# A change to a kernel

A Trainium2 kernel in raw Bass. Each change is traced through the code before it is run; then its result is given, and at the end why.

## The inputs

From the reference program:

~~~python
kernel_name = 'mk_gnn_resnorm_d4_gnn_r64_8df693'
~~~

The reference program's inputs, by name, type and shape:

~~~text
x: float32 [100000, 64]
src: int32 [25000]
dst: int32 [25000]
edge_attr_16: float32 [25000, 16]
edge_weight: float32 [25000]
L0_gnn_W1: float32 [64, 80]
L0_gnn_W2: float32 [64, 64]
L0_gnn_attn: float32 [128]
L0_gnn_bias: float32 [64]
L1_gnn_W_phys: float32 [64, 64]
L1_gnn_W_neur: float32 [64, 64]
L1_gnn_att_w: float32 [128]
L1_gnn_channel_fusion: float32 []
L1_gnn_mlp_w1: float32 [128, 64]
L1_gnn_mlp_b1: float32 [128]
L1_gnn_mlp_w2: float32 [64, 128]
L1_gnn_mlp_b2: float32 [64]
L1_gnn_ln1_g: float32 [64]
L1_gnn_ln1_b: float32 [64]
L1_gnn_ln2_g: float32 [64]
L1_gnn_ln2_b: float32 [64]
L2_gnn_W: float32 [64, 64]
L2_gnn_b: float32 [64]
~~~

## The kernel

This version passes the check below. Parts that the changes do not touch are left out, as marked.

~~~python
import concourse.bass as bass
from concourse import mybir
from contextlib import ExitStack
fp32 = mybir.dt.float32
fp16 = mybir.dt.float16
i32 = mybir.dt.int32
ALU = mybir.AluOpType
ACT = mybir.ActivationFunctionType
AX = mybir.AxisListType
def gnn_resnorm_kernel(nc, x, src, dst, edge_attr, edge_weight, W1, W2, attn, bias0, W_phys, W_neur, att_w,
                       fusion, mlp_w1, mlp_b1, mlp_w2, mlp_b2, ln1_g, ln1_b, ln2_g, ln2_b, L2_W, L2_b, out):
    N, D = x.shape
    E, DE = edge_attr.shape
    HID = mlp_w1.shape[0]
    P = 125
    TC = E // P
    GC = 8
    NGR = TC // GC
    Q = GC // 2
    EW = Q * P
    NB = 1024
    NBLK = -(-N // NB)
    R = 16
    NT = P * R
    NTILE = N // NT
    K = 2
    HB = 782
    HH = HB // 2
    EPS = 1e-5
    NEG = -1e30
    SKIP = 1 << 22
    agg0 = nc.dram_tensor("agg0", (N, D), fp32).ap()
    x2tab = nc.dram_tensor("x2tab", (N, D), fp32).ap()
    acc2 = nc.dram_tensor("acc2", (N, K * D), fp32).ap()
    acc3 = nc.dram_tensor("acc3", (N, K * D), fp32).ap()
    distab = nc.dram_tensor("distab", (128 * HB,), fp32).ap()
# ... lines 37 to 39 left out
    with ctx:
        def sb(name, shape, dt=fp32):
            return ctx.enter_context(nc.sbuf_tensor(name, shape, dt))
# ... lines 43 to 61 left out
        LANES = range(2)
        def lane(name, cols):
            return [sb(f"{name}{l}", [128, cols]) for l in LANES]
# ... lines 65 to 72 left out
        ps = ctx.enter_context(nc.psum_tensor("ps", [128, 8 * 512], fp32))
        def bank(j, n=1):
            return ps[:, 512 * j:512 * (j + n)]
# ... lines 76 to 84 left out
        def in_ag(cols):
            at_[0] += cols
            return agf[:, at_[0] - cols:at_[0]]
# ... lines 88 to 99 left out
        xsf = xsn[:, :, :].rearrange("p t d -> p (t d)")
        xt_ = [0]
        def in_xsn(cols):
            xt_[0] += cols
            return xsf[:, xt_[0] - cols:xt_[0]]
        xrow = [in_xsn(GC * D) for _ in LANES]
        zrow = [in_xsn(GC * D) for _ in LANES]
        g_a = [in_xsn(GC * K * D) for _ in LANES]
        zs = [in_xsn(GC * D) for _ in LANES]
        same_src = [in_xsn(GC * P) for _ in LANES]
        dup = [in_xsn(GC * P) for _ in LANES]
        LOADED = 16 * (2 * 7 + 2 + 2 * 5 + 2 * 5 + 3 + 3 + 4)
        names = {}
        HEAD = 1
        LANED = ("blk_xo", "blk_st", "blk_t1",  "s1_msg", "ln_t", "e2_idx", "e2_kept",  "rows0_used",
                 "onehot_used", "l_act", "l_out")
        HEADED = ("scores_out", "d1_kept", *(f"{name}{l}" for name in LANED for l in LANES))
        def S(name):
            if name not in names:
                names[name] = ctx.enter_context(nc.semaphore(name))
            return names[name]
        def col(v):
            return vec[:, v:v + 1]
        def grp(a, g):
            return a[:, bass.ds(g * GC, GC)]
        def xg(g):
            return xdt[:, bass.ds(g * EW, EW)]
        def xsg(g):
            return xsf[0:P, bass.ds(g * (GC * D), GC * D)]
        def bc(a, d):
            return a.unsqueeze(2).broadcast_to((a.shape[0], a.shape[1], d))
        def t3(a, c=GC):
            return a.rearrange("p (c d) -> p c d", c=c)
        block = ctx.enter_context(nc.Block())
        def groups(eng, body):
            with eng.Fori(0, NGR // 2) as i:
                body(0, i, 2 * i)
                body(1, i, 2 * i + 1)
            body(0, NGR // 2, NGR - 1)
        def group_pairs(eng, *steps):
            with eng.Fori(0, NGR // 2) as i:
                both(*(s(eng, l, i, 2 * i + l) for s in steps for l in LANES))
            both(*(s(eng, 0, NGR // 2, NGR - 1) for s in steps))
        def of_parity(par):
            return (NGR + 1 - par) // 2
        def moved(loop, par, i):
            return 16 * GC * ((0, 2, 3, 4, 5)[loop - 1] * of_parity(par) + (2 if loop == 1 else 1) * i)
        def added(loop, par, i):
            return 16 * (TC // (2 * K) + (GC // K) * ((loop - 4) * of_parity(par) + i))
        def both(*programs):
            at = [next(p) for p in programs]
            while any(a is not None for a in at):
                j = min((j for j in range(len(at)) if at[j] is not None), key=lambda j: at[j])
                at[j] = next(programs[j], None)
        assert NBLK == 2 * (2 * NGR - 1)
        def turn(loop, g):
            return loop * (NGR - 1) + g
        def row(loop, g, l):
            if loop == 1 and isinstance(g, int) and g == NGR - 1 and l == 1:
                return N - NB
            return (2 * turn(loop, g) + l) * NB
        def groups_and_blocks(eng, loop, edges, dense):
            def body(par, i, g):
                if loop == 0 and isinstance(g, int):
                    both(edges(eng, par, i, g))
                else:
                    both(*(dense(eng, l, turn(loop, g)) for l in LANES), edges(eng, par, i, g))
            groups(eng, body)
        def mlp_pe(pe, h, l, n, c, w, w4, pl, bg):
            yield h + 1
            pe.wait_ge(S(f"mlp_h{l}"), n + 1)
            nc.tensor.matmul(bg[:, 0:w], wt[0:64, W1T, :], b_h[l][0:64, 0:w], start=True, stop=True)
            nc.tensor.matmul(bg[:, 512:512 + w], wt[64:128, W1T, :], b_h[l][64:128, 0:w], start=True,
                             stop=True).then_inc(S(f"mlp_m1{l}"), 1)
            nc.tensor.matmul(pl[0][:, 0:w], blk_c[:, :], b_h[l][:, 0:w], start=True, stop=False)
            yield h + 3
            pe.wait_ge(S(f"mlp_gelu{l}"), n + 1)
            nc.tensor.matmul(pl[0][:, 0:w], w2p[:, 0, :], b_gl[l][:, 0:w], start=False, stop=False)
            nc.tensor.matmul(pl[0][:, 0:w], w2p[:, 1, :], b_gl[l][:, 512:512 + w], start=False,
                             stop=True).then_inc(S(f"mlp_m2{l}"), 1)
            yield h + 5
            pe.wait_ge(S(f"squares{l}"), c + 1)
            nc.tensor.matmul(pl[2][:, 0:w], blk_j[:, :], b_s[l][:, 0:w], start=True,
                             stop=True).then_inc(S(f"means{l}"), 1)
            yield h + 8
            pe.wait_ge(S(f"mlp_t{l}"), n + 1)
            nc.tensor.matmul(pl[1][:, 0:w], wt[:, DG2, :], b_h[l][:, 0:w], start=True,
                             stop=True).then_inc(S(f"mlp_d{l}"), 1)
            yield h + 11
            pe.wait_ge(S(f"squares{l}"), c + 2)
            nc.tensor.matmul(pl[2][:, 0:w], blk_j[:, :], b_s[l][:, 0:w], start=True,
                             stop=True).then_inc(S(f"means{l}"), 1)
            yield h + 14
            pe.wait_ge(S(f"mlp_x2{l}"), n + 1)
            for q in range(4):
                last_t = nc.tensor.transpose(pl[0][0:w4, 128 * q:128 * q + 128], b_h[l][:, w4 * q:w4 * q + w4], ident[:, :])
            last_t.then_inc(S(f"mlp_t9{l}"), 1)
        def mlp_act(act, h, l, n, c, w, pl, bg, stored=None):
            yield h + 2
            act.wait_ge(S(f"mlp_m1{l}"), n + 1)
            if stored is not None:
                act.wait_ge(S(f"blk_st{l}"), HEAD + stored)
            nc.scalar.activation(b_gl[l][:, :].rearrange("p (b f) -> p b f", b=2)[:, :, 0:w],
                                 bg.rearrange("p (b f) -> p b f", b=2)[:, :, 0:w], ACT.Gelu,
# ... lines 204 to 218 left out
        def mlp_dve(dve, h, l, n, c, w, pl, x1):
            yield h + 7
            dve.wait_ge(S(f"rstds{l}"), c + 1)
            nc.vector.scalar_tensor_tensor(b_h[l][:, 0:w], pl[0][:, 0:w], col(CR), b_s[l][:, 0:w], ALU.add,
                                           ALU.mult).then_inc(S(f"mlp_t{l}"), 1)
            yield h + 9
            dve.wait_ge(S(f"mlp_d{l}"), n + 1)
            nc.vector.scalar_tensor_tensor(b_h[l][:, 0:w], pl[1][:, 0:w], col(CT), x1, ALU.add,
                                           ALU.add).then_inc(S(f"mlp_v{l}"), 1)
            yield h + 13
            dve.wait_ge(S(f"rstds{l}"), c + 2)
            nc.vector.tensor_tensor(b_h[l][:, 0:w], b_h[l][:, 0:w], b_s[l][:, 0:w], ALU.mult).then_inc(S(f"mlp_x2{l}"), 1)
        def dense_pe(pe, l, n):
            yield 0
            pe.wait_ge(S(f"blk_in{l}"), 16 * (n + 1))
            pe.wait_ge(S(f"blk_xo{l}"), HEAD + n)
            for q in range(4):
                last_t = nc.tensor.transpose(psD[l][0][:, 128 * q:128 * q + 128], xin[l][:, 128 * q:128 * q + 128], ident[:, :])
            last_t.then_inc(S(f"blk_t1{l}"), 1)
            yield 2
            pe.wait_ge(S(f"blk_u{l}"), n + 1)
# ... lines 240 to 261 left out
        def dense_dve(dve, l, n):
            yield 1
            dve.wait_ge(S(f"blk_t1{l}"), HEAD + n + 1)
            nc.vector.tensor_scalar(b_h[l][:, :], psD[l][0][:, :], col(B0), None, ALU.add).then_inc(S(f"blk_u{l}"), 1)
            yield 6
            dve.wait_ge(S(f"rstds{l}"), 4 * n + 1)
# ... lines 268 to 274 left out
            dve.wait_ge(S(f"mlp_t9{l}"), n + 1)
            dve.wait_ge(S(f"blk_st{l}"), HEAD + 16 * n)
            nc.vector.tensor_tensor(g_x[l].rearrange("p (t d) -> p t d", d=D), psD[l][0].rearrange("p (t d) -> p t d", d=D),
                                    b2_row[:, :].unsqueeze(1).broadcast_to((128, 8, D)), ALU.add).then_inc(S(f"blk_xo{l}"), 1)
        g_x = [b_gl[l][:, 512:1024] for l in LANES]
        def dense_load(sp, l, n, row):
            sp.wait_ge(S(f"blk_t1{l}"), HEAD + n)
            sp.dma_start(xin[l][:, :], x[bass.ds(row, NB), :].rearrange("(p t) d -> p (t d)", p=128)).then_inc(
                S(f"blk_in{l}"), 16)
        def dense_store(sp, l, n, row):
            sp.wait_ge(S(f"blk_xo{l}"), HEAD + n + 1)
            sp.dma_start(x2tab[bass.ds(row, NB), :].rearrange("(p t) d -> p (t d)", p=128), g_x[l]).then_inc(
                S(f"blk_st{l}"), 16)
        def end_phase(eng, k):
            eng.drain().then_inc(S("phase"), 1)
            eng.wait_ge(S("phase"), 3 * k)
        def scores0_pe(pe, par, i, g):
            yield 0
# ... lines 293 to 317 left out
        def scores0_act(act, par, i, g):
            yield 2
            act.wait_ge(S("edge_t"), g + 1)
            nc.scalar.activation(e_a[:, 0:EW], psE[0][:, 0:EW], ACT.Identity).then_inc(S("edge_a"), 1)
            yield 5
            act.wait_ge(S("s0_ea_ps"), g + 1)
            nc.scalar.activation(e_b[:, 0:P], psE[0][:, 0:P], ACT.Identity).then_inc(S("s0_ea"), 1)
            yield 8
            act.wait_ge(S("s0_f_ps"), g + 1)
            nc.scalar.activation(e_a[:, 0:EW], psE[1][:, 0:EW], ACT.Identity).then_inc(S("s0_fs"), 1)
# ... lines 328 to 344 left out
        def carries_pe(pe, k, n):
            pe.wait_ge(S("seg_ends"), k)
            nc.tensor.transpose(psA[0][0:n, 0:P], edge_col[:, 0:n], ident[0:P, 0:P]).then_inc(S("seg_rows_ps"), 1)
            pe.wait_ge(S("seg_rows"), k)
            src_rows = rows[0:n, 0:P] if k % 2 == 1 else rows[0:n, 1:P + 1]
            nc.tensor.transpose(psB[0][0:P, 0:n], src_rows, ident[0:n, 0:n]).then_inc(S("seg_carry_ps"), 1)
        def carries_dve(dve, k, n, flags, start, op0, op1):
            dve.wait_ge(S("seg_rows_ps"), k)
            if k % 2 == 1:
                nc.vector.memset(rows[0:n, 0:1], start)
                o, a, b = rows[0:n, 1:P + 1], row_flags[0:n, flags, :], psA[0][0:n, 0:P]
            else:
                nc.vector.memset(rows[0:n, P:P + 1], start)
                o, a, b = rows[0:n, 0:P][:, ::-1], row_flags[0:n, flags, ::-1], psA[0][0:n, 0:P][:, ::-1]
            nc.vector.tensor_tensor_scan(o, a, b, start, op0, op1).then_inc(S("seg_rows"), 1)
            dve.wait_ge(S("seg_carry_ps"), k)
            nc.vector.tensor_copy(carry[:, 0:n], psB[0][0:P, 0:n]).then_inc(S("seg_carry"), 1)
            dve.wait_ge(S("seg_carry"), k)
        def softmax_dve(dve, m, step):
            k = 6 * m
            def own(ins):
                step[0] += 1
                ins.then_inc(S("seg_step"), 1)
                dve.wait_ge(S("seg_step"), step[0])
            def scan(o, a, b, init, op0, op1, back):
                f = (lambda v: v[:, ::-1]) if back else (lambda v: v)
                own(nc.vector.tensor_tensor_scan(f(o), f(a), f(b), init, op0, op1))
# ... lines 372 to 392 left out
        def softmax_act(act, m):
            act.wait_ge(S("seg_x"), m + 1)
            nc.scalar.activation(score[:, :], sm2[:, :], ACT.Exp).then_inc(S("seg_exp"), 1)
        def sums_dve(dve, m, step):
            k = 6 * m
            def own(ins):
                step[0] += 1
                ins.then_inc(S("seg_step"), 1)
                dve.wait_ge(S("seg_step"), step[0])
            own(nc.vector.tensor_tensor(ag[0:P, :, :], xsn[0:P, :, :].rearrange("p t d -> p d t"),
                                        sm1[:, :].unsqueeze(1).broadcast_to((P, D, TC)), ALU.mult))
            def scan_all(flags, back):
                def scan(a, f):
                    nc.vector.tensor_tensor_scan(a, f, a, 0.0, ALU.mult, ALU.add)
                if back:
                    for d in range(D):
                        scan(ag[0:P, d, ::-1], flags[:, ::-1])
                else:
                    U = 8
                    with dve.Fori(0, D // U) as i:
                        for u in range(U):
                            scan(ag[0:P, bass.ds(i * U + u, 1), :].rearrange("p o t -> p (o t)"), flags[:, :])
                own(dve.drain())
            def add_carry(run):
                U = 8
                with dve.Fori(0, D // U) as i:
                    for u in range(U):
                        a = ag[0:P, bass.ds(i * U + u, 1), :].rearrange("p o t -> p (o t)")
                        nc.vector.scalar_tensor_tensor(a, run[:, :], carry[:, bass.ds(i * U + u, 1)], a, ALU.mult, ALU.add)
                own(dve.drain())
# ... lines 423 to 434 left out
        def x1_pe(pe, at, s, a_ready, n, c, xsrc, w, agg, sq, c_ps, j_ps, j_free=None):
            yield at[0]
            pe.wait_ge(*a_ready)
            nc.tensor.matmul(c_ps[:, 0:EW], blk_c[:, :], xsrc, start=True, stop=False)
            nc.tensor.matmul(c_ps[:, 0:EW], w, agg, start=False, stop=True).then_inc(S(f"ln_c{s}"), 1)
            yield at[2]
            pe.wait_ge(S(f"squares{s}"), c + 1)
            if j_free is not None:
                pe.wait_ge(*j_free)
            nc.tensor.matmul(j_ps[:, 0:EW], blk_j[:, :], sq, start=True, stop=True).then_inc(S(f"means{s}"), 1)
        def x1_act(act, at, s, n, c, bias, sq, c_ps, j_ps):
            yield at[1]
            act.wait_ge(S(f"ln_c{s}"), n + 1)
            nc.scalar.activation(sq, c_ps[:, 0:EW], ACT.Square, bias=bias).then_inc(S(f"squares{s}"), 1)
            yield at[3]
            act.wait_ge(S(f"means{s}"), c + 1)
            nc.scalar.activation(sq, j_ps[:, 0:EW], ACT.Abs_reciprocal_sqrt, bias=col(EPSV)).then_inc(S(f"rstds{s}"), 1)
        AT2 = (6, 8, 10, 12)
        ATL = (3, 4, 5, 6)
# ... lines 454 to 467 left out
        def dst1_act(act, par, i, g):
            yield 4
            act.wait_ge(S("edge_t"), NGR + g + 1)
            nc.scalar.activation(e_a[:, 0:EW], psE[0][:, 0:EW], ACT.Identity).then_inc(S("edge_a"), 1)
            yield from x1_act(act, AT2, "_e", g, g, col(CB0), e_b[:, 0:EW], psE[1], psE[0])
            yield 16
            act.wait_ge(S("edge_x"), NGR + g + 1)
            nc.scalar.activation(xg(g), e_c[:, 0:EW], ACT.Identity).then_inc(S("d1_kept"), 1)
# ... lines 476 to 490 left out
        NDENSE = 2 * NGR - 1
        def lane_count(l, loop, i):
            return 4 * NDENSE + {3: i, 4: of_parity(l) + 3 * i, 5: 4 * of_parity(l) + i}[loop]
        def src1_pe(pe, l, i, g):
            A, B, G, H = psL[l]
# ... lines 496 to 512 left out
        def src1_act(act, l, i, g):
            A, B, G, H = psL[l]
            yield 2
            act.wait_ge(S(f"ln_t{l}"), HEAD + i + 1)
            nc.scalar.activation(b_x1[l][:, 0:EW], A[:, 0:EW], ACT.Identity)
            nc.scalar.activation(b_gl[l][:, 0:EW], B[:, 0:EW], ACT.Identity).then_inc(S(f"ln_at{l}"), 1)
            yield from x1_act(act, ATL, l, i, lane_count(l, 3, i), col(CB0), b_s[l][:, 0:EW], B, G)
        def src1_dve(dve, l, i, g):
            A, B, G, H = psL[l]
# ... lines 522 to 538 left out
        def unique_pe(pe, l, n):
            pe.wait_ge(S(f"msg_sf{l}"), n + 1)
            for k in range(GC):
                o = psL_GH[l][0:P, 512 * (k // 4) + P * (k % 4):512 * (k // 4) + P * (k % 4) + P]
                last_b = nc.tensor.matmul(o, sf[l][:, k:k + 1].broadcast_to((P, P)), ident[0:P, 0:P], start=True, stop=True)
            last_b.then_inc(S(f"msg_src_ps{l}"), 1)
        def summed_pe(pe, l, n, o):
            pe.wait_ge(S(f"msg_same{l}"), n + 1)
            pe.wait_ge(S(f"msg_zs{l}"), n + 1)
            for k in range(GC):
                last_z = nc.tensor.matmul(o[0:P, D * k:D * k + D], same_src[l][0:P, P * k:P * k + P],
                                          zs[l][0:P, D * k:D * k + D], start=True, stop=True)
            last_z.then_inc(S(f"msg_z_ps{l}"), 1)
        def same_dve(dve, l, n):
            dve.wait_ge(S(f"msg_src_ps{l}"), n + 1)
            for b in range(2):
                last_m = nc.vector.tensor_tensor(t3(same_src[l][0:P, 4 * P * b:4 * P * b + 4 * P], 4),
                                                 t3(psL_GH[l][0:P, 512 * b:512 * b + 4 * P], 4),
                                                 bc(sf[l][:, 4 * b:4 * b + 4], P), ALU.is_equal)
            last_m.then_inc(S(f"msg_same{l}"), 1)
        def dst2_pe(pe, l, i, g):
            A, B, G, H = psL[l]
# ... lines 561 to 565 left out
            for q in range(Q):
                last_t = nc.tensor.transpose(A[:, P * q:P * q + P], g_s[l][0:P, 128 * q:128 * q + 128], ident[0:P, 0:P])
            last_t.then_inc(S(f"ln_t{l}"), 1)
            yield from x1_pe(pe, ATL, l, (S(f"ln_at{l}"), n + 1), n, c, xg(g), blk_c[:, :], b_gl[l][:, 0:EW], b_s[l][:, 0:EW], B, G,
                             (S(f"msg_same{l}"), i + 1))
# ... lines 571 to 579 left out
        def dst2_act(act, l, i, g):
            A, B, G, H = psL[l]
            n, c = of_parity(l) + i, lane_count(l, 4, i)
            yield 2
            act.wait_ge(S(f"ln_t{l}"), HEAD + n + 1)
            nc.scalar.activation(b_gl[l][:, 0:EW], A[:, 0:EW], ACT.Gelu).then_inc(S(f"ln_at{l}"), 1)
            yield 4
# ... lines 587 to 594 left out
            act.wait_ge(S(f"mlp_x2{l}"), NDENSE + i + 1)
            nc.scalar.activation(xg(g), b_h[l][:, 0:EW], ACT.Identity).then_inc(S(f"e2_kept{l}"), 1)
        def dst2_dve(dve, l, i, g):
            A, B, G, H = psL[l]
            n, c = of_parity(l) + i, lane_count(l, 4, i)
            yield 0
            dve.wait_ge(S(f"e2_idx{l}"), HEAD + 4 * i)
            nc.vector.tensor_copy(sf[l][:, :], grp(src_i, g)).then_inc(S(f"msg_sf{l}"), 1)
            dve.wait_ge(S(f"ln_t{l}"), HEAD + n)
            nc.vector.tensor_copy(t3(g_s[l][0:P, :]), ag[0:P, :, bass.ds(g * GC, GC)].rearrange("p d t -> p t d")).then_inc(
                S(f"ln_rows{l}"), 1)
# ... lines 606 to 609 left out
            nc.vector.tensor_tensor(t3(dup[l][0:P, :]), t3(same_src[l][0:P, :]),
                                    low[0:P, 0:P].unsqueeze(1).broadcast_to((P, GC, P)), ALU.mult).then_inc(S(f"e2_idx{l}"), 1)
            yield 6
            dve.wait_ge(S(f"e2_idx{l}"), HEAD + 4 * i + 1)
            nc.vector.tensor_reduce(cnt[l][:, :], t3(dup[l][0:P, :]), AX.X, ALU.add).then_inc(S(f"e2_idx{l}"), 1)
            yield 7
            dve.wait_ge(S(f"rstds{l}"), c + 1)
            dve.wait_ge(S(f"e2_kept{l}"), HEAD + i)
            nc.vector.scalar_tensor_tensor(b_h[l][:, 0:EW], B[:, 0:EW], col(G1), b_s[l][:, 0:EW], ALU.mult,
                                           ALU.mult).then_inc(S(f"mlp_h{l}"), 1)
# ... lines 620 to 628 left out
            yield 23
            dve.wait_ge(S(f"e2_idx{l}"), HEAD + 4 * i + 2)
            nc.vector.tensor_scalar(cnt[l][:, :], cnt[l][:, :], 1.0, float(SKIP), ALU.min, ALU.mult)
            nc.vector.scalar_tensor_tensor(sf[l][:, :], sf[l][:, :], float(K), chain_of[:, :], ALU.mult, ALU.add).then_inc(
                S(f"e2_idx{l}"), 1)
            dve.wait_ge(S(f"e2_idx{l}"), HEAD + 4 * i + 3)
            for c in range(K):
                dve.wait_ge(S(f"added{c}{l}"), added(4, l, i))
            nc.vector.tensor_tensor(grp(acc_i, g), cnt[l][:, :], sf[l][:, :], ALU.add)
            nc.vector.tensor_tensor(ix_b[l][:, :], cnt[l][:, :], sf[l][:, :], ALU.add).then_inc(S(f"e2_idx{l}"), 1)
            yield 25
            dve.wait_ge(S(f"msg_z_ps{l}"), i + 1)
            nc.vector.tensor_copy(zrow[l][0:P, :], A[0:P, :]).then_inc(S(f"msg_zrow{l}"), 1)
        def dst3_pe(pe, l, i, g):
            A, B, G, H = psL[l]
# ... lines 644 to 648 left out
            for q in range(Q):
                last_t = nc.tensor.transpose(A[:, P * q:P * q + P], xin[l][0:P, 128 * q:128 * q + 128], ident[0:P, 0:P])
            last_t.then_inc(S(f"ln_t{l}"), 1)
            yield from x1_pe(pe, ATL, l, (S(f"ln_at{l}"), n + 1), n, c, xg(g), blk_c[:, :], b_x1[l][:, 0:EW], b_s[l][:, 0:EW], B, G,
                             (S(f"msg_same{l}"), of_parity(l) + i + 1))
            yield 8
            pe.wait_ge(S(f"ln_x{l}"), of_parity(l) + i + 1)
            for q in range(Q):
                last_t = nc.tensor.transpose(A[0:P, 128 * q:128 * q + 128], b_h[l][:, P * q:P * q + P], ident[:, :])
# ... lines 658 to 660 left out
        def dst3_act(act, l, i, g):
            A, B, G, H = psL[l]
            n, c = 2 * of_parity(l) + i, lane_count(l, 5, i)
            yield 2
            act.wait_ge(S(f"ln_t{l}"), HEAD + n + 1)
            nc.scalar.activation(b_x1[l][:, 0:EW], A[:, 0:EW], ACT.Identity).then_inc(S(f"ln_at{l}"), 1)
            yield from x1_act(act, ATL, l, n, c, col(C2), b_s[l][:, 0:EW], B, G)
        def dst3_dve(dve, l, i, g):
            A, B, G, H = psL[l]
# ... lines 670 to 675 left out
            nc.vector.tensor_copy(ix_a[l][:, :], grp(dst_i, g + 2)).then_inc(S(f"idx{l}"), 1)
            dve.wait_ge(S(f"part{l}"), of_parity(l) + i + 1)
            nc.vector.tensor_tensor(t3(xin[l][0:P, :]), t3(b_gl[l][0:P, 0:512]), bc(grp(dis, g), D), ALU.mult).then_inc(
                S(f"ln_rows{l}"), 1)
# ... lines 680 to 686 left out
            dve.wait_ge(S(f"rows_ps{l}"), n + 1)
            nc.vector.tensor_tensor(t3(zs[l][0:P, :]), t3(A[0:P, :]), bc(grp(ew, g), D), ALU.mult).then_inc(S(f"msg_zs{l}"), 1)
            yield 11
            dve.wait_ge(S(f"msg_z_ps{l}"), m + 1)
            for c in range(K):
                dve.wait_ge(S(f"added{c}{l}"), added(5, l, i))
            nc.vector.tensor_copy(ix_b[l][:, :], grp(acc_i, g))
            nc.vector.tensor_copy(zrow[l][0:P, :], B[0:P, :]).then_inc(S(f"msg_zrow{l}"), 1)
        at_[0] = 0
        f_x2 = [[in_ag(R * D) for _ in range(2)] for _ in LANES]
        f_a2 = [[in_ag(R * K * D) for _ in range(2)] for _ in LANES]
        f_dis = [[in_ag(R) for _ in range(2)] for _ in LANES]
        f_out = [in_xsn(R * D) for _ in LANES]
        f_u = [in_xsn(R * D), xsf[:, 0:R * D]]
        l_st = [in_ag(R * 6) for _ in LANES]
        l_m, l_d, l_v, l_rs, l_nb = ([in_ag(R) for _ in LANES] for _ in range(5))
        assert NTILE == 2 * NGR
        def t3r(a):
            return a.rearrange("p (r d) -> p r d", r=R)
        def by_rows(table, row):
            return table[bass.ds(row, NT), :].rearrange("(p r) d -> p (r d)", p=P)
        def variance_dve(dve, l, n, u):
            def own(k, ins):
                ins.then_inc(S(f"l_step{l}"), 1)
                dve.wait_ge(S(f"l_step{l}"), n + k)
            for r in range(R):
                st = nc.vector.bn_stats(l_st[l][0:P, 6 * r:6 * r + 6], u[0:P, D * r:D * r + D])
            own(1, st)
            s = l_st[l][0:P, :].rearrange("p (r c) -> p r c", c=6)
            me, ve, mo, vo = s[:, :, 1], s[:, :, 2], s[:, :, 4], s[:, :, 5]
            nc.vector.tensor_tensor(l_m[l][0:P, :], me, mo, ALU.add)
            nc.vector.tensor_tensor(l_v[l][0:P, :], ve, vo, ALU.add)
            own(2, nc.vector.tensor_tensor(l_d[l][0:P, :], me, mo, ALU.subtract))
            own(3, nc.vector.scalar_tensor_tensor(l_d[l][0:P, :], l_d[l][0:P, :], 0.25, l_d[l][0:P, :], ALU.mult, ALU.mult))
            nc.vector.scalar_tensor_tensor(l_v[l][0:P, :], l_v[l][0:P, :], 1.0 / D, l_d[l][0:P, :], ALU.mult,
                                           ALU.add).then_inc(S(f"l_stats{l}"), 1)
        def shift_dve(dve, l):
            nc.vector.scalar_tensor_tensor(l_nb[l][0:P, :], l_m[l][0:P, :], -0.5, l_rs[l][0:P, :], ALU.mult,
                                           ALU.mult).then_inc(S(f"l_stats{l}"), 1)
        def rstd_act(l):
            nc.scalar.activation(l_rs[l][0:P, :], l_v[l][0:P, :], ACT.Abs_reciprocal_sqrt, bias=vec[0:P, EPSV:EPSV + 1]).then_inc(
                S(f"l_act{l}"), 1)
        def normalise_act(l, rows_, u, o):
            for r in rows_:
                last_n = nc.scalar.activation(o[0:P, D * r:D * r + D], u[0:P, D * r:D * r + D], ACT.Identity,
                                              bias=l_nb[l][0:P, r:r + 1], scale=l_rs[l][0:P, r:r + 1])
            last_n.then_inc(S(f"l_act{l}"), 1)
        def all_load(sp, l, t, g):
            row, s = (2 * g + t) * NT, S(f"l_in{'ab'[t]}{l}")
            sp.dma_start(f_x2[l][t][0:P, :], by_rows(x2tab, row)).then_inc(s, 16)
            sp.dma_start(f_a2[l][t][0:P, :], by_rows(acc2, row)).then_inc(s, 16)
            sp.dma_start(f_dis[l][t][0:P, :], distab[bass.ds(row, NT)].rearrange("(p r) -> p r", p=P)).then_inc(s, 16)
        def all_act(act, l, i, g):
            for t in range(2):
                n = 2 * i + t
                yield (4.5, 12)[t]
                act.wait_ge(S(f"l_stats{l}"), 2 * n + 1)
                act.wait_ge(S(f"l_act{l}"), HEAD + 2 * n)
                rstd_act(l)
                yield (8.5, 14)[t]
                act.wait_ge(S(f"l_stats{l}"), 2 * n + 2)
                act.wait_ge(S(f"l_out{l}"), HEAD + 16 * n)
                normalise_act(l, range(R), f_u[l], f_out[l])
                act.wait_ge(S(f"l_act{l}"), HEAD + 2 * n + 2)
                act.dma_start(by_rows(x2tab, (2 * g + t) * NT), f_out[l][0:P, :]).then_inc(S(f"l_out{l}"), 16)
        def all_dve(dve, l, i, g):
            for t in range(2):
                n = 2 * i + t
                def own(k, ins):
                    ins.then_inc(S(f"l_step{l}"), 1)
                    dve.wait_ge(S(f"l_step{l}"), 5 * n + k)
                yield (2.2, 9.2)[t]
                dve.wait_ge(S(f"l_in{'ab'[t]}{l}"), 48 * (i + 1))
                dve.wait_ge(S(f"l_act{l}"), HEAD + 2 * n)
                a = f_a2[l][t][0:P, :].rearrange("p (r k d) -> p r k d", r=R, k=K)
                u = f_u[l][0:P, :]
                own(1, nc.vector.tensor_tensor(t3r(u), a[:, :, 0, :], a[:, :, 1, :], ALU.add))
                own(2, nc.vector.tensor_tensor(t3r(u), t3r(u), bc(f_dis[l][t][0:P, :], D), ALU.mult))
                nc.vector.tensor_tensor(u, u, f_x2[l][t][0:P, :], ALU.add).then_inc(S(f"l_read{l}"), 1)
                yield (3.5, 11.4)[t]
                dve.wait_ge(S(f"l_read{l}"), n + 1)
                variance_dve(dve, l, 5 * n + 2, f_u[l])
                yield (6.5, 13)[t]
                dve.wait_ge(S(f"l_act{l}"), HEAD + 2 * n + 1)
                shift_dve(dve, l)
        xt_[0] = 0
        l_x3, l_out = ([in_xsn(R * D) for _ in LANES] for _ in range(2))
        l_a3 = [in_xsn(R * K * D) for _ in LANES]
        l_u = [in_xsn(R * D) for _ in LANES]
        def tiles_before(l):
            return 2 * of_parity(l)
        def tiles(eng, steps):
            with eng.Fori(0, NTILE // 2) as i:
                both(steps(eng, 0, i), steps(eng, 1, i))
        def last_load(sp, l, i, row):
            sp.wait_ge(S(f"l_sums{l}"), 2 * i)
            sp.dma_start(l_x3[l][0:P, :], by_rows(x2tab, row)).then_inc(S(f"l_ina{l}"), 16)
            sp.dma_start(l_a3[l][0:P, :], by_rows(acc3, row)).then_inc(S(f"l_ina{l}"), 16)
        def last_pool(pool, l, i):
            yield 0
            pool.wait_ge(S(f"l_ina{l}"), 48 * of_parity(l) + 32 * (i + 1))
            pool.sem_inc(S("pool_turn"))
            a3 = l_a3[l][0:P, :].rearrange("p (r k d) -> p r k d", r=R, k=K)
            nc.gpsimd.tensor_tensor(a3[:, :, 0, :], a3[:, :, 0, :], a3[:, :, 1, :], ALU.add).then_inc(S(f"l_sums{l}"), 1)
            pool.wait_ge(S(f"l_sums{l}"), 2 * i + 1)
            pool.wait_ge(S(f"l_act{l}"), HEAD + 2 * tiles_before(l) + 3 * i)
            pool.sem_inc(S("pool_turn"))
            nc.gpsimd.tensor_tensor(t3r(l_u[l][0:P, :]), a3[:, :, 0, :], t3r(l_x3[l][0:P, :]), ALU.add).then_inc(
                S(f"l_sums{l}"), 1)
        def last_act(act, l, i):
            b, c = 2 * tiles_before(l) + 2 * i, 2 * tiles_before(l) + 3 * i
            yield 2
            act.wait_ge(S(f"l_stats{l}"), b + 1)
            act.wait_ge(S(f"l_act{l}"), HEAD + c)
            rstd_act(l)
            yield 4
            act.wait_ge(S(f"l_stats{l}"), b + 2)
            act.wait_ge(S(f"l_out{l}"), HEAD + 16 * (tiles_before(l) + i))
            normalise_act(l, range(R // 2), l_u[l], l_out[l])
            yield 6
            act.wait_ge(S(f"l_act{l}"), HEAD + c + 3)
            act.dma_start(by_rows(out, (2 * i + l) * NT), l_out[l][0:P, :]).then_inc(S(f"l_out{l}"), 16)
        def last_dve(dve, l, i):
            c = 2 * tiles_before(l) + 3 * i
            yield 1
            dve.wait_ge(S(f"l_sums{l}"), 2 * i + 2)
            variance_dve(dve, l, 5 * tiles_before(l) + 3 * i, l_u[l])
            yield 3
            dve.wait_ge(S(f"l_act{l}"), HEAD + c + 1)
            shift_dve(dve, l)
            yield 5
            dve.wait_ge(S(f"l_stats{l}"), 2 * tiles_before(l) + 2 * i + 2)
            dve.wait_ge(S(f"l_out{l}"), HEAD + 16 * (tiles_before(l) + i))
            for r in range(R // 2, R):
                last_n = nc.vector.tensor_scalar(l_out[l][0:P, D * r:D * r + D], l_u[l][0:P, D * r:D * r + D],
                                                 l_rs[l][0:P, r:r + 1], l_nb[l][0:P, r:r + 1], ALU.mult, ALU.add)
            last_n.then_inc(S(f"l_act{l}"), 1)
        VECS = ((B0, bias0), (G1, ln1_g), (LB1, ln1_b), (G2, ln2_g), (LB2, ln2_b), (MB2, mlp_b2), (L2B, L2_b))
        MATS = ((0, W2), (1, W1[:, 0:D]), (2, W_phys), (3, W_neur), (4, L2_W))
        @block.sync
        def _(sp):
            for name in HEADED:
                sp.sem_inc(S(name), HEAD)
            sp.wait_ge(S("cleared"), 1)
            n = 0
            def get(o, a):
                nonlocal n
                sp.dma_start(o, a).then_inc(S("loaded"), 16)
                n += 16
# ... lines 836 to 859 left out
            def fill(table, part, parts, s):
                v = table.rearrange("n d -> (n d)").rearrange("(p r f) -> p r f", p=128, f=zero.shape[1])
                n = v.shape[1] // parts
                sp.dma_start(v[:, bass.ds(part * n, n), :], zero[:, :].unsqueeze(1).broadcast_to((128, n, v.shape[2]))).then_inc(
                    S(s), 16)
# ... lines 865 to 872 left out
            def edge_load(par, i, g):
                sp.dma_start(ea_s[par][0:P, :], eav[:, bass.ds(g * (GC * DE), GC * DE)]).then_inc(S(f"ea_in{par}"), 16)
            def feed(loop, par, i, g):
                peeled = isinstance(g, int)
                n = turn(loop, g)
# ... lines 878 to 888 left out
                if loop == 0 and not (peeled and g + 2 >= NGR):
                    sp.wait_ge(S(f"rows0_used{par}"), HEAD + i + 1)
                    edge_load(par, i + 1, g + 2)
            edge_load(0, 0, 0)
# ... lines 893 to 907 left out
                    all_load(sp, l, t, l)
            with sp.Fori(0, NGR // 2 - 1) as i:
                for t in range(2):
                    for l in LANES:
                        sp.wait_ge(S(f"l_read{l}"), 2 * i + t + 1)
                        all_load(sp, l, t, 2 * i + 2 + l)
            for t in range(2):
                sp.wait_ge(S("l_read0"), NGR - 2 + t)
                all_load(sp, 0, t, NGR - 1)
            for par in LANES:
                for c in range(K):
                    sp.wait_ge(S(f"added{c}{par}"), added(6, par, 0))
                sp.wait_ge(S(f"l_out{par}"), HEAD + 16 * tiles_before(par))
            for l in LANES:
                last_load(sp, l, 0, l * NT)
            with sp.Fori(0, NTILE // 2 - 1) as i:
                for l in LANES:
                    last_load(sp, l, i + 1, (2 * i + 2 + l) * NT)
            for l in LANES:
                sp.wait_ge(S(f"l_out{l}"), HEAD + 16 * (tiles_before(l) + NTILE // 2))
        @block.gpsimd
        def _(pool):
            nc.gpsimd.memset(ident[:, :], 1.0).then_inc(S("pool_c"), 1)
            nc.gpsimd.memset(low[:, :], 1.0).then_inc(S("pool_c"), 1)
            pool.wait_ge(S("pool_c"), 2)
            nc.gpsimd.affine_select(out=ident[:, :], in_=ident[:, :], pattern=[[-1, 128]], compare_op=ALU.is_equal, fill=0.0,
                                    base=0, channel_multiplier=1).then_inc(S("pool_c"), 1)
            nc.gpsimd.affine_select(out=low[:, :], in_=low[:, :], pattern=[[-1, 128]], compare_op=ALU.is_gt, fill=0.0,
                                    base=0, channel_multiplier=1).then_inc(S("pool_c"), 1)
            nc.gpsimd.iota(iota_lo32, pattern=[[1, 128]], base=0, channel_multiplier=0,
                           allow_small_or_imprecise_dtypes=True).then_inc(S("pool_c"), 1)
            nc.gpsimd.iota(iota_hi32, pattern=[[1, HB]], base=0, channel_multiplier=0,
                           allow_small_or_imprecise_dtypes=True).then_inc(S("pool_c"), 1)
            nc.gpsimd.iota(chain_of[:, :], pattern=[[0, GC // K], [1, K]], base=0, channel_multiplier=0,
                           allow_small_or_imprecise_dtypes=True).then_inc(S("pool_c"), 1)
            def at(ap):
                return bass.IndirectOffsetOnAxis(ap=ap, axis=0)
            def gather(o, table, ix, s):
                pool.indirect_dma_start(out=o, out_offset=None, in_=table, in_offset=at(ix)).then_inc(s, 16)
            def scatter(table, rows_n, ix, a, s, add=False):
                kw = dict(compute_op=ALU.add) if add else {}
                pool.indirect_dma_start(out=table, out_offset=at(ix), in_=a, in_offset=None, bounds_check=rows_n - 1,
                                        oob_is_err=False, **kw).then_inc(s, 16)
            def cols(a, k, w=D):
                return a[0:P, w * k:w * k + w]
            def g0(par, i, g):
                pool.wait_ge(S(f"idx{par}"), i + 1)
                pool.wait_ge(S(f"rows0_used{par}"), HEAD + i)
                pool.sem_inc(S("pool_turn"))
                for k in range(GC):
                    gather(cols(g_s[par], k), x, ix_a[par][:, k:k + 1], S(f"moved{par}"))
                    gather(cols(g_d[par], k), x, ix_b[par][:, k:k + 1], S(f"moved{par}"))
# ... lines 960 to 964 left out
            def s1(par, i, g):
                pool.wait_ge(S("d1_idx"), g + 1)
                pool.sem_inc(S("pool_turn"))
                for k in range(GC):
                    scatter(agg0, N, ix_a[par][:, k:k + 1], cols(g_s[par], k), S(f"moved{par}"))
# ... lines 970 to 973 left out
            def g3(par, i, g):
                pool.wait_ge(S(f"idx{par}"), of_parity(par) + 1 + i + 1)
                pool.sem_inc(S("pool_turn"))
                for k in range(GC):
                    gather(cols(g_s[par], k), agg0, ix_b[par][:, k:k + 1], S(f"moved{par}"))
            groups(pool, g3)
            for l in LANES:
                pool.wait_ge(S(f"blk_st{l}"), HEAD + 16 * NDENSE)
            pool.wait_ge(S("zeroed2"), 16 * NGR)
            def chain_wait(loop, c, par, i, k):
                if k >= K:
                    pool.wait_ge(S(f"added{c}{par}"), added(loop, par, i) + 16 * (k // K))
                elif par == 0:
                    pool.wait_ge(S(f"added{c}1"), added(loop, 1, i))
                else:
                    pool.wait_ge(S(f"added{c}0"), added(loop, 0, i + 1))
                pool.sem_inc(S("pool_turn"))
            def s2(par, i, g):
                pool.wait_ge(S(f"e2_xrow{par}"), i + 1)
                pool.sem_inc(S("pool_turn"))
                for k in range(GC // 2):
                    scatter(x2tab, N, ix_a[par][:, k:k + 1], cols(xrow[par], k), S(f"moved{par}"))
                pool.wait_ge(S(f"msg_zrow{par}"), i + 1)
                for k in range(GC):
                    chain_wait(4, k % K, par, i, k)
                    scatter(acc2_rows, N * K, ix_b[par][:, k:k + 1], cols(zrow[par], k), S(f"added{k % K}{par}"), add=True)
                    if k % 2:
                        j = GC // 2 + k // 2
                        scatter(x2tab, N, ix_a[par][:, j:j + 1], cols(xrow[par], j), S(f"moved{par}"))
# ... lines 1003 to 1009 left out
            def g6(par, i, g):
                pool.wait_ge(S(f"idx{par}"), 2 * (of_parity(par) + 1) + i + 1)
                pool.sem_inc(S("pool_turn"))
                for k in range(GC):
                    gather(cols(g_a[par], k, K * D), acc2, ix_a[par][:, k:k + 1], S(f"moved{par}"))
            def s3(par, i, g):
                pool.wait_ge(S(f"msg_zrow{par}"), of_parity(par) + i + 1)
                for k in range(GC):
                    chain_wait(5, k % K, par, i, k)
                    scatter(acc3_rows, N * K, ix_b[par][:, k:k + 1], cols(zrow[par], k), S(f"added{k % K}{par}"), add=True)
# ... lines 1020 to 1031 left out
        def _(pe):
            pe.wait_ge(S("pool_c"), 7)
            pe.wait_ge(S("consts"), 1)
            z = oh_hi[0][0:P, 0:HH]
            pe.wait_ge(S("hist_ready"), 1)
            for h in range(2):
                last_h = nc.tensor.matmul(psGH[0][:, 512 * h:512 * h + HH], oh_lo[0][0:P, :], z, start=True, stop=False)
            last_h.then_inc(S("hist_pe"), 1)
            with pe.Fori(0, TC // 2) as i:
                for l in LANES:
                    pe.wait_ge(S(f"onehot{l}"), i + 1)
                    for h in range(2):
                        last_h = nc.tensor.matmul(psGH[0][:, 512 * h:512 * h + HH], oh_lo[l][0:P, :],
                                                  oh_hi[l][0:P, HH * h:HH * h + HH], start=False, stop=False)
                    last_h.then_inc(S(f"onehot_used{l}"), 1)
            pe.wait_ge(S("hist_ready"), 2)
            for h in range(2):
                last_h = nc.tensor.matmul(psGH[0][:, 512 * h:512 * h + HH], oh_lo[0][0:P, :], z, start=False, stop=True)
            last_h.then_inc(S("hist_pe"), 1)
            pe.wait_ge(S("loaded"), LOADED)
            nc.tensor.matmul(psA[0][:, 0:128], wbd[:, 0, :], blk_c[:, :], start=True, stop=True)
            for m in range(1, 4):
                nc.tensor.matmul(psA[0][:, 128 * m:128 * m + 128], wbd[:, m, :], ident[:, :], start=True, stop=True)
            nc.tensor.matmul(psB[0][:, 0:128], wbd[:, 4, :], ident[:, :], start=True, stop=True)
            nc.tensor.transpose(psB[0][:, 128:256], w1d, ident[:, :])
            nc.tensor.matmul(psB[0][:, 256:320], w2s[0:D, :], blk_c[0:D, 0:D], start=True, stop=True)
            nc.tensor.transpose(psB[0][0:DE, 384:384 + D], w1e_s[0:D, :], ident[0:D, 0:D]).then_inc(S("setup_ps"), 1)
            pe.wait_ge(S("w_made"), 1)
            for j, v in enumerate((B0, CR, LB2, L2B)):
                nc.tensor.matmul(psA[1][:, j:j + 1], blk_c[:, :], col(v), start=True, stop=True)
            nc.tensor.matmul(psA[1][:, 4:5], wt[0:D, W1T, :], vec[0:D, LB1:LB1 + 1], start=True, stop=True)
            for f in range(4):
                last_f = nc.tensor.matmul(psB[1][0:D, P * f:P * f + P], ends[:, f:f + 1].broadcast_to((P, D)),
                                          ident[0:P, 0:P], start=True, stop=True)
            last_f.then_inc(S("setup_ps"), 1)
            end_phase(pe, 1)
            groups_and_blocks(pe, 0, scores0_pe, dense_pe)
            end_phase(pe, 2)
            for k, n in enumerate((1, 1, 1, 1, D, D)):
                carries_pe(pe, k + 1, n)
            end_phase(pe, 3)
            groups_and_blocks(pe, 1, dst1_pe, dense_pe)
            end_phase(pe, 4)
            group_pairs(pe, src1_pe)
            end_phase(pe, 5)
            for k, n in enumerate((1, 1, 1, 1, D, D)):
                carries_pe(pe, 6 + k + 1, n)
            end_phase(pe, 6)
            group_pairs(pe, dst2_pe)
            end_phase(pe, 7)
            group_pairs(pe, dst3_pe)
        @block.scalar
        def _(act):
            act.wait_ge(S("loaded"), LOADED)
            nc.scalar.activation(col(FUN), col(FUS), ACT.Sigmoid).then_inc(S("fusion"), 1)
            act.wait_ge(S("deg_max"), 1)
            nc.scalar.activation(deg, deg, ACT.Abs_reciprocal_sqrt).then_inc(S("deg_rs"), 1)
            end_phase(act, 1)
            groups_and_blocks(act, 0, scores0_act, dense_act)
            end_phase(act, 2)
            softmax_act(act, 0)
            end_phase(act, 3)
            groups_and_blocks(act, 1, dst1_act, dense_act)
            end_phase(act, 4)
            group_pairs(act, src1_act)
            end_phase(act, 5)
            softmax_act(act, 1)
            end_phase(act, 6)
            group_pairs(act, dst2_act)
            end_phase(act, 7)
            group_pairs(act, dst3_act, all_act)
            tiles(act, last_act)
# ... lines 1104 to 1106 left out
            def own(ins):
                step[0] += 1
                ins.then_inc(S("seg_step"), 1)
                dve.wait_ge(S("seg_step"), step[0])
# ... lines 1111 to 1224 left out
_INS = ['x', 'src', 'dst', 'edge_attr_16', 'edge_weight', 'L0_gnn_W1', 'L0_gnn_W2', 'L0_gnn_attn', 'L0_gnn_bias',
# ... lines 1226 to 1228 left out
def kernel(**inputs):
# ... lines 1230 to 1235 left out
    for name in _INS:
# ... lines 1237 to 1240 left out
        args.append(nc.dram_tensor(f"in_{name}_dram", a.shape, _mybir.dt.from_np(a.dtype), kind="ExternalInput").ap())
    shape = inputs["x"].shape
    args.append(nc.dram_tensor("out_0_dram", shape, _mybir.dt.float32, kind="ExternalOutput").ap())
# ... lines 1244 to 1247 left out
~~~

## The check

Each version is built for the chip and then run in the instruction-level simulator with its race detector on. The run must end, and the outputs must be finite and agree with the reference within bounds. A version can fail by a data race, a semaphore race, a deadlock, NaN or inf, wrong values, a read of memory that it has not written, or a refusal by the build. The simulator fills memory that was never written with NaN and refuses most reads of bytes that still belong to an earlier tile. The race detector takes semaphore waits and drains, with what follows from them, as order. Queue order serves between TensorE's matmuls and transposes, except in the row-tile case below; on another engine it does not order a compute instruction's write after an earlier compute instruction's read, whatever the distance. It also counts as data races, when nothing orders them, two engines on one PSUM bank and 32-partition quadrant, reads included; two matmuls from different row tiles of one tiling mode into one bank and quadrant; and two Pool instructions in which different Q7 cores both read or both write the same 16 partitions, the cores being counted from each operand's start partition. A wait on an engine's compute instruction covers its earlier compute instructions. Most reads of SBUF or PSUM bytes last written under another tensor's name are refused, padding included.

## Change 1, to the kernel above

~~~diff
--- before.py
+++ after.py
@@ -112,7 +112,7 @@
         names = {}
         HEAD = 1
         LANED = ("blk_xo", "blk_st", "blk_t1",  "s1_msg", "ln_t", "e2_idx", "e2_kept",  "rows0_used",
-                 "onehot_used", "l_act", "l_out")
+                 "onehot_used", "l_act", "l_outa", "l_outb")
         HEADED = ("scores_out", "d1_kept", *(f"{name}{l}" for name in LANED for l in LANES))
         def S(name):
             if name not in names:
@@ -146,10 +146,10 @@
             return 16 * GC * ((0, 2, 3, 4, 5)[loop - 1] * of_parity(par) + (2 if loop == 1 else 1) * i)
         def added(loop, par, i):
             return 16 * (TC // (2 * K) + (GC // K) * ((loop - 4) * of_parity(par) + i))
-        def both(*programs):
+        def both(*programs, lags=()):
             at = [next(p) for p in programs]
             while any(a is not None for a in at):
-                j = min((j for j in range(len(at)) if at[j] is not None), key=lambda j: at[j])
+                j = min((j for j in range(len(at)) if at[j] is not None), key=lambda j: at[j] + (lags[j] if lags else 0))
                 at[j] = next(programs[j], None)
         assert NBLK == 2 * (2 * NGR - 1)
         def turn(loop, g):
@@ -158,12 +158,13 @@
             if loop == 1 and isinstance(g, int) and g == NGR - 1 and l == 1:
                 return N - NB
             return (2 * turn(loop, g) + l) * NB
+        EDGE_LAG = (10, 0.5)
         def groups_and_blocks(eng, loop, edges, dense):
             def body(par, i, g):
                 if loop == 0 and isinstance(g, int):
                     both(edges(eng, par, i, g))
                 else:
-                    both(*(dense(eng, l, turn(loop, g)) for l in LANES), edges(eng, par, i, g))
+                    both(*(dense(eng, l, turn(loop, g)) for l in LANES), edges(eng, par, i, g), lags=(0, 0, EDGE_LAG[loop]))
             groups(eng, body)
         def mlp_pe(pe, h, l, n, c, w, w4, pl, bg):
             yield h + 1
@@ -696,8 +697,7 @@
         f_x2 = [[in_ag(R * D) for _ in range(2)] for _ in LANES]
         f_a2 = [[in_ag(R * K * D) for _ in range(2)] for _ in LANES]
         f_dis = [[in_ag(R) for _ in range(2)] for _ in LANES]
-        f_out = [in_xsn(R * D) for _ in LANES]
-        f_u = [in_xsn(R * D), xsf[:, 0:R * D]]
+        f_u = [[in_xsn(R * D), in_xsn(R * D)], [in_xsn(R * D), xsf[:, 0:R * D]]]
         l_st = [in_ag(R * 6) for _ in LANES]
         l_m, l_d, l_v, l_rs, l_nb = ([in_ag(R) for _ in LANES] for _ in range(5))
         assert NTILE == 2 * NGR
@@ -731,6 +731,7 @@
                 last_n = nc.scalar.activation(o[0:P, D * r:D * r + D], u[0:P, D * r:D * r + D], ACT.Identity,
                                               bias=l_nb[l][0:P, r:r + 1], scale=l_rs[l][0:P, r:r + 1])
             last_n.then_inc(S(f"l_act{l}"), 1)
+        AT_SUM, AT_VARIANCE, AT_RSTD, AT_SHIFT, AT_NORMALISE = (2.2, 9.2), (3.5, 11.4), (4.5, 12), (6.5, 13), (8.5, 14)
         def all_load(sp, l, t, g):
             row, s = (2 * g + t) * NT, S(f"l_in{'ab'[t]}{l}")
             sp.dma_start(f_x2[l][t][0:P, :], by_rows(x2tab, row)).then_inc(s, 16)
@@ -739,34 +740,35 @@
         def all_act(act, l, i, g):
             for t in range(2):
                 n = 2 * i + t
-                yield (4.5, 12)[t]
+                yield AT_RSTD[t]
                 act.wait_ge(S(f"l_stats{l}"), 2 * n + 1)
                 act.wait_ge(S(f"l_act{l}"), HEAD + 2 * n)
                 rstd_act(l)
-                yield (8.5, 14)[t]
+                yield AT_NORMALISE[t]
                 act.wait_ge(S(f"l_stats{l}"), 2 * n + 2)
-                act.wait_ge(S(f"l_out{l}"), HEAD + 16 * n)
-                normalise_act(l, range(R), f_u[l], f_out[l])
+                normalise_act(l, range(R), f_u[l][t], f_u[l][t])
                 act.wait_ge(S(f"l_act{l}"), HEAD + 2 * n + 2)
-                act.dma_start(by_rows(x2tab, (2 * g + t) * NT), f_out[l][0:P, :]).then_inc(S(f"l_out{l}"), 16)
+                act.dma_start(by_rows(x2tab, (2 * g + t) * NT), f_u[l][t][0:P, :]).then_inc(
+                    S(f"l_out{'ab'[t]}{l}"), 16)
         def all_dve(dve, l, i, g):
             for t in range(2):
                 n = 2 * i + t
                 def own(k, ins):
                     ins.then_inc(S(f"l_step{l}"), 1)
                     dve.wait_ge(S(f"l_step{l}"), 5 * n + k)
-                yield (2.2, 9.2)[t]
+                yield AT_SUM[t]
                 dve.wait_ge(S(f"l_in{'ab'[t]}{l}"), 48 * (i + 1))
-                dve.wait_ge(S(f"l_act{l}"), HEAD + 2 * n)
+                dve.wait_ge(S(f"l_out{'ab'[t]}{l}"), 16 * i)
                 a = f_a2[l][t][0:P, :].rearrange("p (r k d) -> p r k d", r=R, k=K)
-                u = f_u[l][0:P, :]
+                u = f_u[l][t][0:P, :]
                 own(1, nc.vector.tensor_tensor(t3r(u), a[:, :, 0, :], a[:, :, 1, :], ALU.add))
                 own(2, nc.vector.tensor_tensor(t3r(u), t3r(u), bc(f_dis[l][t][0:P, :], D), ALU.mult))
                 nc.vector.tensor_tensor(u, u, f_x2[l][t][0:P, :], ALU.add).then_inc(S(f"l_read{l}"), 1)
-                yield (3.5, 11.4)[t]
+                yield AT_VARIANCE[t]
                 dve.wait_ge(S(f"l_read{l}"), n + 1)
-                variance_dve(dve, l, 5 * n + 2, f_u[l])
-                yield (6.5, 13)[t]
+                dve.wait_ge(S(f"l_act{l}"), HEAD + 2 * n)
+                variance_dve(dve, l, 5 * n + 2, f_u[l][t])
+                yield AT_SHIFT[t]
                 dve.wait_ge(S(f"l_act{l}"), HEAD + 2 * n + 1)
                 shift_dve(dve, l)
         xt_[0] = 0
@@ -801,11 +803,11 @@
             rstd_act(l)
             yield 4
             act.wait_ge(S(f"l_stats{l}"), b + 2)
-            act.wait_ge(S(f"l_out{l}"), HEAD + 16 * (tiles_before(l) + i))
+            act.wait_ge(S(f"l_outa{l}"), HEAD + 16 * (of_parity(l) + i))
             normalise_act(l, range(R // 2), l_u[l], l_out[l])
             yield 6
             act.wait_ge(S(f"l_act{l}"), HEAD + c + 3)
-            act.dma_start(by_rows(out, (2 * i + l) * NT), l_out[l][0:P, :]).then_inc(S(f"l_out{l}"), 16)
+            act.dma_start(by_rows(out, (2 * i + l) * NT), l_out[l][0:P, :]).then_inc(S(f"l_outa{l}"), 16)
         def last_dve(dve, l, i):
             c = 2 * tiles_before(l) + 3 * i
             yield 1
@@ -816,7 +818,7 @@
             shift_dve(dve, l)
             yield 5
             dve.wait_ge(S(f"l_stats{l}"), 2 * tiles_before(l) + 2 * i + 2)
-            dve.wait_ge(S(f"l_out{l}"), HEAD + 16 * (tiles_before(l) + i))
+            dve.wait_ge(S(f"l_outa{l}"), HEAD + 16 * (of_parity(l) + i))
             for r in range(R // 2, R):
                 last_n = nc.vector.tensor_scalar(l_out[l][0:P, D * r:D * r + D], l_u[l][0:P, D * r:D * r + D],
                                                  l_rs[l][0:P, r:r + 1], l_nb[l][0:P, r:r + 1], ALU.mult, ALU.add)
@@ -917,14 +919,15 @@
             for par in LANES:
                 for c in range(K):
                     sp.wait_ge(S(f"added{c}{par}"), added(6, par, 0))
-                sp.wait_ge(S(f"l_out{par}"), HEAD + 16 * tiles_before(par))
+                for t in "ab":
+                    sp.wait_ge(S(f"l_out{t}{par}"), 16 * of_parity(par))
             for l in LANES:
                 last_load(sp, l, 0, l * NT)
             with sp.Fori(0, NTILE // 2 - 1) as i:
                 for l in LANES:
                     last_load(sp, l, i + 1, (2 * i + 2 + l) * NT)
             for l in LANES:
-                sp.wait_ge(S(f"l_out{l}"), HEAD + 16 * (tiles_before(l) + NTILE // 2))
+                sp.wait_ge(S(f"l_outa{l}"), HEAD + 16 * (of_parity(l) + NTILE // 2))
         @block.gpsimd
         def _(pool):
             nc.gpsimd.memset(ident[:, :], 1.0).then_inc(S("pool_c"), 1)
~~~

### Trace

1. Hunks in order, contents only.
 - `LANED`: `l_out` becomes `l_outa`, `l_outb`. Both names are in `HEADED`, per lane.
 - `both` gains `lags`. `EDGE_LAG = (10, 0.5)` is used by `groups_and_blocks` for the edges program.
 - `f_out` is removed, and `f_u` becomes four buffers `f_u[l][t]` in `xsn`.
 - Offsets in `all_act` and `all_dve` get names. The values are unchanged.
 - `all_act`: the `l_out` wait is removed, normalise works in place, and the store goes from `f_u[l][t]` on `l_out{a,b}{l}`.
 - `all_dve`: a wait on `l_out{a,b}{l}` for `16 * i` is added, and the `l_act` wait moves behind the sum.
 - `last_act`, `last_dve` and the SP tail use `l_outa`. The SP wait before the first `last_load` covers a and b at `16 * of_parity(par)`.

2. Constants. `HB = 782` gives at least N rows, and `assert NBLK == 2 * (2 * NGR - 1)` with `assert NTILE == 2 * NGR` and NT = 2000 fits N = 100000, NBLK = 98, NGR = 25, TC = 200. So `of_parity(0)` = 13, `of_parity(1)` = 12, and `tiles_before` = 26 and 24.

3. Lags. The key becomes `at[j] + lag`, the same on every engine that calls `groups_and_blocks`. If each wait looks back to a smaller key, is a cycle possible? Inside edges or inside dense, all keys move together, so relative order holds. Only a dependency between the two programs could turn round. Printed dense steps use `psD`, `b_h[l]`, `xin[l]`; printed edge steps use `psE`, `e_a`, `e_b`, `e_c`. No printed semaphore crosses. The bodies of `scores0_pe`, `dst1_pe`, `dense_act` and `feed` are partly left out, so nothing more is claimed there.

4. Space in `xsn`. With D = 64: xrow 1024 columns, zrow 1024, g_a 2048, zs 1024, same_src 2000, dup 2000, together 9120. Before, three further pieces of 1024 reached 12192. Now `f_u[0][0]` is 9120:10144, `f_u[0][1]` 10144:11168, `f_u[1][0]` 11168:12192, and `f_u[1][1]` is `xsf[:, 0:1024]`. The total is equal. Columns 0:1024 are both `xrow` lanes, used in `s2`, before the loop holding `all_*`; the old `f_u[1]` had the same place.

5. First trip, lane 0, t = 0, n = 0. DVE writes `f_u[0][0]` three times, with own steps 1 and 2, then `l_read` to 1. It waits for that, waits `l_act` >= 1 (met by HEAD), and runs the statistics with steps 3 to 5. `l_stats` is 1, ACT makes rstd, `l_act` is 2, the shift raises `l_stats` to 2, and ACT normalises with `l_act` at 3. The store waits `HEAD + 2 * n + 2` = 3. These counts agree.

6. Moved `l_act` wait. Could the sum of tile n run over something that tile n-1 still needs? The sum writes only `f_u[l][t]`, and tile n-1 uses the other t. `l_st`, `l_m`, `l_v`, `l_d` are written in `variance_dve`, which still sits behind `HEAD + 2 * n`, the end of normalise n-1. `l_nb` comes later still. Closed by that moved line.

7. In-place normalise. Each activation reads and writes the same 64 columns of one row. Its earlier reader `bn_stats` precedes `l_stats` = 2n+2, on which ACT waits. Operands are fp32 in SBUF, legal on ScalarE.

8. Reuse of `f_u[l][t]`, trip i = 1, lane 0, t = 0. The store of trip 0 reads `f_u[0][0]`. ACT's own wait on the store is gone, so the only protection is DVE's `dve.wait_ge(S(f"l_out{'ab'[t]}{l}"), 16 * i)`. What is the semaphore's value once the store has finished? SP ran `sp.sem_inc(S(name), HEAD)` for each `HEADED` name, and `l_outa0` is one, so it starts at 1. The store adds 16: 17 when complete. The wait asks 16.

9. Value 16 is 1 + 15. The Trainium skill's DMA page says that each participating engine posts a +1 after its own data, and only the full 16 means that all has landed. With 125 partitions, fewer engines may be used, and the sequencer posts the rest at once; for 125 rows the largest common divisor up to 16 is 5, so 11 are posted at once and the last of the five is the one not awaited. DVE may then overwrite up to 25 partitions of `f_u[0][0]` while the trip-0 store still reads them.

10. Middle and last trips. i = 6: the wait is 96, the full value is 97, and 96 is reached with one share of the sixth store missing. i = 12: 192 against 193. The shortfall is one on every trip after the first. At i = 0 the wait is 0, met trivially, and there is no earlier store.

11. Does another wait cover the store? DVE's `l_act` and `l_step` waits cover ACT compute only. `l_in{a,b}` loads come from SP after `l_read`, and SP in that loop waits on no `l_out`. ACT waits on `l_act`, not on the DMA. Nothing else covers it in the printed lines.

12. SP before the last phase. `sp.wait_ge(S(f"l_out{t}{par}"), 16 * of_parity(par))`: lane 0 asks 208 while complete is 209; lane 1 asks 192 while complete is 193. Then `last_load(sp, 0, 0, 0)` reads `x2tab` rows that the stores wrote, and writes `l_x3[0]` = columns 0:1024, which is `f_u[1][1]`, the source of the last lane 1 b store. The same missing share leaves the first pair unordered at a second place.

13. Correction to certainty: if the simulator raises a DMA semaphore by 16 in one stroke, 1 goes to 17 and the wait for 16 is met only by the complete store; so also 192 to 209 in further strokes. The Trainium skill describes single increments, but does not say how the simulator counts. The fault is real by the chip's rule, its detection less sure.

14. Last phase. `last_act` waits `HEAD + 16 * (of_parity(l) + i)` on `l_outa`: lane 0 at i = 0 asks 209, complete is 209. i = 24: 1 + 16 * 37 = 593. The end on SP is `HEAD + 16 * (13 + 25)` = 609, and 13 + 25 stores give 609. These carry HEAD and agree, so the two waits of steps 8 and 12 are the odd ones. `l_outb` has no waits with HEAD at all.

15. Weighing. No count lies above what is reached, so no hang follows. The lag change is clean in the printed lines. The weak point is the pair of waits short by HEAD: first the DVE write of `f_u[l][t]` at trip 1 against the earlier store's read, then SP's loads against the last stores. The forecast is a data race there, with a sizeable chance that whole-DMA increments hide it and the version passes.

Verdict before the run: it fails with a data race (chance of passing: 40 in 100).

### Result

The version failed with a semaphore race.

~~~text
SemaphoreRace: DVE (I-5877) waits for semaphore $122 l_outa0 >= 16, which can be met part-way through Activation (I-3829) (incremented it to 17): on hardware the wait may pass before all of it has landed.
~~~

## Trying a fix

Steps 8 and 9 found this fault: DVE (I-5877) asks `l_outa0` for 16 at i = 1, while the store on Activation (I-3829) completes it at 17. Both the DVE wait and step 12's SP wait need `HEAD`; their matching stores already count above it.

~~~diff
--- before.py
+++ after.py
@@ -759,5 +759,5 @@
                 yield AT_SUM[t]
                 dve.wait_ge(S(f"l_in{'ab'[t]}{l}"), 48 * (i + 1))
-                dve.wait_ge(S(f"l_out{'ab'[t]}{l}"), 16 * i)
+                dve.wait_ge(S(f"l_out{'ab'[t]}{l}"), HEAD + 16 * i)
                 a = f_a2[l][t][0:P, :].rearrange("p (r k d) -> p r k d", r=R, k=K)
                 u = f_u[l][t][0:P, :]
@@ -921,5 +921,5 @@
                     sp.wait_ge(S(f"added{c}{par}"), added(6, par, 0))
                 for t in "ab":
-                    sp.wait_ge(S(f"l_out{t}{par}"), 16 * of_parity(par))
+                    sp.wait_ge(S(f"l_out{t}{par}"), HEAD + 16 * of_parity(par))
             for l in LANES:
                 last_load(sp, l, 0, l * NT)
~~~

DVE now waits for 17 at i = 1 and 193 at i = 12, and SP for 209 and 193, each the value of complete stores. None exceeds what is reached, so no hang follows, and at i = 0 the initial `HEAD` suffices. Space is unchanged. The remaining risk is a second fault hidden so far, mainly where the lags reorder dense and edge steps in left-out lines; the printed lines show none, so a pass is likely. Chance of passing: 90 in 100.

The patched version passed the check.

The pass confirms the two raised waits together; neither was tested alone, and the patched version was not run on a chip. The patch cures the fault: each wait now demands complete stores, with no more order than reusing `f_u[l][t]` and reading `x2tab` back need. It gives up nothing of the change: the buffers per `t`, the in-place normalise, the lags and the moved `l_act` wait all stay. The printed lines show no other place to mend.

## Why change 1 failed

The rule that decides the case is in the Trainium skill's DMA page: a DMA's semaphore climbs in partial steps, and only the full 16 means that its data has landed. By that rule a chip would be exposed at both waits. Before the change, ACT waited `HEAD + 16 * n` before it reused `f_out`, and SP waited `HEAD + 16 * tiles_before(par)` before `last_load`.

The trace in hindsight. Steps 8 to 12 reach the fault with right numbers, at both places. Step 15 gave it the wrong class: "The forecast is a data race there". Step 9 had already derived a wait that is met part-way through an increment. That is a defect of the wait itself, which the checker reports as a semaphore race. The trace ranked the consequence in memory above it.

Step 13 also went wrong. It supposed that increments in one stroke might hide the fault and lowered the certainty. The run shows that the checker treats a DMA increment as divisible, as the chip's rule has it. The "192 to 209" of step 13 is also off by one: even in whole strokes the semaphore would go from 193 to 209. The printed `HEADED` loop and the missing `HEAD` in `16 * i` were enough to show the fault by the chip's rule; how the checker counts is shown only by its message.

Step 11 is wrong to say that the `l_step` waits cover ACT compute: only DVE instructions raise `l_step`. Its conclusion stands, since neither wait covers the store.

The failing run named the DVE wait alone. The SP wait of step 12 rests on the same arithmetic, and the patched version mended both at once.

To carry over. When a change splits or renames a semaphore that starts at a non-zero head value, recount every wait on the new names against head plus 16 per completed DMA. A wait that can be met part-way through a DMA's increment of 16, with nothing else ordering the whole DMA before it, is a semaphore race in itself, whatever memory it guards.
